# A change to a kernel

A Trainium2 kernel in raw Bass. Each change is traced through the code before it is run; then its result is given, and at the end why.

## The inputs

From the reference program:

~~~python
kernel_name = 'mk_cond_seq_d2_seqx_r4_2cb022'
~~~

The reference program's inputs, by name, type and shape:

~~~text
x: float32 [128, 64, 256]
cond_1024: float32 [128, 256]
mask_BxS_bf1: bool [128, 64]
L0_cond_g1_w: float32 [256, 256]
L0_cond_g1_b: float32 [256]
L0_cond_b1_w: float32 [256, 256]
L0_cond_b1_b: float32 [256]
L0_cond_a1_w: float32 [256, 256]
L0_cond_a1_b: float32 [256]
L0_cond_g2_w: float32 [256, 256]
L0_cond_g2_b: float32 [256]
L0_cond_b2_w: float32 [256, 256]
L0_cond_b2_b: float32 [256]
L0_cond_a2_w: float32 [256, 256]
L0_cond_a2_b: float32 [256]
L0_cond_ln1_g: float32 [256]
L0_cond_ln1_b: float32 [256]
L0_cond_ln2_g: float32 [256]
L0_cond_ln2_b: float32 [256]
L0_cond_qkv_w: float32 [256, 768]
L0_cond_qkv_b: float32 [768]
L0_cond_proj_w: float32 [256, 256]
L0_cond_proj_b: float32 [256]
L0_cond_fc1_w: float32 [256, 1024]
L0_cond_fc1_b: float32 [1024]
L0_cond_fc2_w: float32 [1024, 256]
L0_cond_fc2_b: float32 [256]
L1_cond_wq: float32 [256, 256]
L1_cond_bq: float32 [256]
L1_cond_wk: float32 [256, 256]
L1_cond_bk: float32 [256]
L1_cond_wv: float32 [256, 256]
L1_cond_bv: float32 [256]
L1_cond_wo: float32 [256, 256]
L1_cond_bo: float32 [256]
L1_cond_ln1_g: float32 [256]
L1_cond_ln1_b: float32 [256]
L1_cond_ada1_w: float32 [256, 512]
L1_cond_ada1_b: float32 [512]
L1_cond_ln2_g: float32 [256]
L1_cond_ln2_b: float32 [256]
L1_cond_ada2_w: float32 [256, 512]
L1_cond_ada2_b: float32 [512]
L1_cond_ff_w1: float32 [256, 1024]
L1_cond_ff_b1: float32 [1024]
L1_cond_ff_w2: float32 [1024, 256]
L1_cond_ff_b2: float32 [256]
~~~

## The kernel

This version passes the check below. Parts that the changes do not touch are left out, as marked.

~~~python
from contextlib import ExitStack
import concourse.bass as bass
from concourse import mybir
F32 = mybir.dt.float32
F32R = mybir.dt.float32r
U8 = mybir.dt.uint8
ALU = mybir.AluOpType
ACT = mybir.ActivationFunctionType
AX = mybir.AxisListType
P = 128
NB, S, D = 128, 64, 256
H, HD = 16, 16
FF = 4 * D
KC = D // P
MC = FF // P
TILE = 512
G = TILE // P
TB = TILE // S
NT = NB * S // TILE
NX, NJ = 2, 4
VB = HD + 1
VROW = H * VB
EPS = 1e-5
GATE = 0.1
SCORE_SCALE = HD ** -0.5
BIG = 2.0 ** 100
ROT = HD // 2
W_QKV, W_PROJ = 0, KC * 3 * D
# ... lines 29 to 35 stand in the diff
        def sb(name, shape, dt=F32):
            return ctx.enter_context(nc.sbuf_tensor(name, shape, dt))
        def bank(name):
            return ctx.enter_context(nc.psum_tensor(name, [P, 512], F32))
        def sem(name):
            return ctx.enter_context(nc.semaphore(name))
        x_tiles = t["x"].rearrange("b s d -> (b s) d").rearrange("(t g p) d -> t p g d", g=G, p=P)
        mid = nc.dram_tensor("mid", [NB * S, D], F32, kind="Internal").ap()
        mid_tiles = mid.rearrange("(t g p) d -> t p g d", g=G, p=P)
        out_tiles = out.rearrange("b s d -> (b s) d").rearrange("(t g p) d -> t p g d", g=G, p=P)
        gates = [nc.dram_tensor(f"gates{n}", [NB, D], F32, kind="Internal").ap() for n in range(2)]
        gbias = [nc.dram_tensor(f"gated_bias{n}", [NB, D], F32, kind="Internal").ap() for n in range(2)]
        gate_tiles = [g.rearrange("(t g b) d -> t b g d", g=G, b=2) for g in gates]
        gbias_tiles = [g.rearrange("(t g b) d -> t b g d", g=G, b=2) for g in gbias]
        mask_rows = nc.dram_tensor("mask_rows", [NB, S], F32, kind="Internal").ap()
        mask_tiles = mask_rows.rearrange("(t b) s -> t (b s)", b=TB)
        wgt = [sb("wgt_hi", [P, W_ALL], F32R), sb("wgt_lo", [P, W_ALL], F32R)]
        TE = G * D
        raw = sb("w_raw", [P, 2 * TE])
        def tokens(ap):
            return ap.rearrange("p (g d) -> p g d", g=G)
        x_buf = sb("x_in", [P, TE])
        x_in = tokens(x_buf[:, :])
        res_buf = sb("x_res", [P, TE])
        x_res = tokens(res_buf[:, :])
        zn_buf = sb("zn", [P, TE])
        zn = tokens(zn_buf[:, :])
        wm = sb("x1_bias", [P, 2 * TE])
        x1b, x1m = tokens(wm[:, 0:TE]), tokens(wm[:, TE:2 * TE])
        gate_buf = sb("gates", [P, 3 * TE])
        gate1, gbias1, gate2 = (tokens(gate_buf[:, n * TE:(n + 1) * TE]) for n in range(3))
        rot = sb("rotation", [P, 3 * TE])
        rot_sin, rot_swap, rot_sum = (rot[:, n * TE:(n + 1) * TE].rearrange("p (r n) -> p r n", r=KC) for n in range(3))
        exps = sb("exps", [P, 2, TILE])
        yb = [sb("y_hi", [P, KC, TILE], F32R), sb("y_lo", [P, KC, TILE], F32R)]
        zb = [sb("z_hi", [P, KC, TILE], F32R), sb("z_lo", [P, KC, TILE], F32R)]
        flat = [sb("q_flat", [P, G, KC, 2, P], F32R), sb("k_flat", [P, G, KC, 2, P], F32R)]
        qpad = [sb(f"q_pad{n}", [P, KC, 2, 2, NX, S], F32R) for n in range(2)]
        kpad = [sb(f"k_pad{n}", [P, KC, 2, NJ, P], F32R) for n in range(2)]
# ... lines 75 to 77 left out
        ot = [sb("ot_hi", [P, NX, P], F32R), sb("ot_lo", [P, NX, P], F32R)]
        hact = sb("hact", [P, 2, TILE])
        hb = [sb("h_hi", [P, 2, TILE], F32R), sb("h_lo", [P, 2, TILE], F32R)]
# ... lines 81 to 84 left out
        bo_bc = sb("bo_bc", [P, D])
        b2_bc = sb("b2_bc", [P, D])
        qk_bias = sb("qk_bias", [P, 2, 2 * KC])
        v_bias = sb("v_bias", [P, 2, NX])
        b1_col = sb("b1_col", [P, 2, MC])
# ... lines 90 to 102 left out
        rtab = sb("rtab", [P, 2, S])
        mrow = sb("mrow", [P, TILE], F32R)
        mean_w = sb("mean_w", [P, P], F32R)
        mask_u8 = sb("mask_u8", [P, S], U8)
# ... lines 107 to 110 left out
        mod_raw = [gate_buf[:, n * KC * D:(n + 1) * KC * D].rearrange("p (k n) -> p k n", k=KC) for n in range(6)]
        ada_raw = [rot[:, n * TE:(n + 1) * TE].rearrange("p (k n) -> p k n", k=KC) for n in range(2)]
        mask01 = exps[:, 0, 0:2 * S].rearrange("p (a s) -> p a s", a=2)
        mask_add = exps[:, 0, 2 * S:3 * S]
        bias_rows = exps[:, 1, :].rearrange("p (n d) -> p n d", n=2)
        cond_sb = hact[:, 0, 0:D]
# ... lines 117 to 120 left out
        B = [bank("B0"), bank("B1")]
        C = bank("C")
        Dk = [bank("D0"), bank("D1")]
        E = bank("E")
# ... lines 125 to 140 left out
        pe_yt, y_scaled, y_aff, y_hi, y_lo = sem("pe_yt"), sem("y_scaled"), sem("y_aff"), sem("y_hi"), sem("y_lo")
        pe_qk, qk_hi, qk_lo = sem("pe_qk"), sem("qk_hi"), sem("qk_lo")
# ... lines 143 to 147 left out
        pe_ot, ot_hi, ot_lo = sem("pe_ot"), sem("ot_hi"), sem("ot_lo")
        pe_proj, proj_gated, proj_read, xres_ready = sem("pe_proj"), sem("proj_gated"), sem("proj_read"), sem("xres_ready")
# ... lines 150 to 152 left out
        pe_zt, z_scaled, z_aff, z_hi, z_lo = sem("pe_zt"), sem("z_scaled"), sem("z_aff"), sem("z_hi"), sem("z_lo")
        pe_f1, gelu, h_hi, h_lo, pe_f2 = sem("pe_f1"), sem("gelu"), sem("h_hi"), sem("h_lo"), sem("pe_f2")
# ... lines 155 to 157 left out
        def upto(u, n, k):
            return u * n + k
# ... lines 160 to 169 left out
        def w_slice(part, base, width, k, lo, n):
            return wgt[part][:, base + k * width + lo:base + k * width + lo + n]
        W_PIECES = ("v", "qk00", "qk01", "qk10", "qk11")
        def qkv_piece(kind, region, turned):
            if kind == "v":
                return region[:, W_QKV:W_PROJ].rearrange("p (k n) -> p k n", k=KC)[:, :, 2 * D:3 * D]
            k, x = int(kind[2]), int(kind[3])
            part = region[:, W_QKV + k * 3 * D:W_QKV + k * 3 * D + 2 * D]
            if turned:
                return part.rearrange("p (n j d x) -> p n j d x", j=NJ, d=HD, x=NX)[:, :, :, :, x]
            return part.rearrange("p (n x j d) -> p n x j d", j=NJ, d=HD, x=NX)[:, :, x, :, :]
        W_AT = (None, slice(W_PROJ, W_FF1), slice(W_FF1, W_FF2), slice(W_FF2, W_ALL))
        def ff_piece(n, region, q):
            if n == 2:
                return region.rearrange("p (k n) -> p k n", k=KC)[:, :, 2 * q * P:2 * (q + 1) * P]
            return region[:, 2 * q * D:2 * (q + 1) * D]
        def w_source(n, layer):
            if n < 2:
                return raw[:, :] if n == 0 else raw[:, W_PROJ:W_FF1]
# ... lines 189 to 191 left out
        def by_seq(ap):
            return ap.rearrange("p (b s) -> p b s", s=S)
# ... lines 194 to 199 left out
        def value_views(pair, b, h):
            dst = vb[h * S:(h + 1) * S, 4 * pair + b:4 * pair + b + 3:2, :].rearrange(
                "p g (n e) -> p g n e", e=2 * VB)[:, :, :, h * VB:h * VB + HD]
            src = B[pair][b * S:(b + 1) * S, :].rearrange("p (g n h d) -> p g n h d", g=2, h=2, d=HD)[:, :, :, h, :]
            return dst, src
        def ones_view(h, lo, n):
            return vb[h * S:(h + 1) * S, lo:lo + n, :].rearrange("p b (n e) -> p b n e", e=2 * VB)[:, :, :, h * VB + HD]
        def head_rows(x):
            return E[:, 0:2 * P].rearrange("p (b x q) -> p b x q", b=2, x=NX)[:, :, x, :]
# ... lines 209 to 212 left out
        NSPREAD = 16 * (NX + NJ)
# ... lines 214 to 235 left out
        def _(sp):
            w = [{k[8:]: v for k, v in t.items() if k.startswith(f"L{n}_cond_")} for n in range(2)]
            def ld(done, dst, src, **kw):
                sp.dma_start(dst, src, **kw).then_inc(done, 16)
# ... lines 240 to 243 left out
            def ld_column(done, dst, vec, p=P):
                ld(done, dst, vec.rearrange("(c p) -> p c", p=p), allow_slow_non_contiguous=True)
            def columns(done, layer, n, mod_bias):
                for k, what in enumerate("gb"):
# ... lines 248 to 250 left out
            def projection(layer, proj_w):
                for c in range(KC):
                    ld(w_in[1], raw[c * half:(c + 1) * half, W_PROJ:W_FF1].rearrange("r (x n) -> r x n", x=NX),
                       proj_w[c * P:(c + 1) * P, :].rearrange("(x r) n -> r x n", x=NX))
            def qk_columns(layer, vecs):
                width = 2 * KC // len(vecs)
                for j in range(NJ):
                    for x in range(NX):
                        for n, vec in enumerate(vecs):
                            ld(bias_in[layer], qk_bias[32 * j + x:32 * (j + 1):NX, layer, n * width:(n + 1) * width],
                               vec.rearrange("(n x j d) -> x j d n", x=NX, j=NJ, d=HD)[x, j],
# ... lines 262 to 268 left out
            qkv = raw[:, W_QKV:W_PROJ].rearrange("p (k n) -> p k n", k=KC)
            def begin():
                ld(cond_in, cond_sb, t["cond_1024"])
                ld(x_loaded, x_in, x_tiles[0])
                for n, m in enumerate(("g1", "b1")):
# ... lines 274 to 276 left out
                qk_columns(0, [w[0]["qkv_b"][0:2 * D]])
                other_columns(0, w[0]["qkv_b"][2 * D:3 * D], w[0]["fc1_b"])
                projection(0, w[0]["proj_w"])
                for n, m in enumerate(("a1", "a2")):
# ... lines 281 to 284 left out
                for n, m in enumerate(("g2", "b2")):
# ... lines 286 to 288 left out
                ld(w_in[3], w_raw[2].rearrange("p (k n) -> p k n", k=MC), rows(w[0]["fc2_w"]))
# ... lines 290 to 299 left out
            def third():
                sp.wait_ge(w_lo[2], 4)
                for n in range(2):
                    ld(mods_in[2], ada_raw[n], rows(w[1][f"ada{n + 1}_w"]))
                    columns(mods_in[2], 1, n, [w[1][f"ada{n + 1}_b"][D:2 * D], w[1][f"ada{n + 1}_b"][0:D]])
# ... lines 305 to 311 left out
                for n, m in enumerate("qkv"):
                    ld(w_in[0], qkv[:, :, n * D:(n + 1) * D], rows(w[1]["w" + m]))
                projection(1, w[1]["wo"])
            def spread_keys(tile, g):
                wait_apart(sp, sp_passed, (pe_s, upto(tile, 2 * G, 2 * g - 2)))
                n = g % 2
                for j in range(NJ):
                    r = slice(32 * j, 32 * (j + 1))
                    sp.dma_start(kpad[n][r, :, :, j, :].rearrange("p c q n -> p (c q) n").bitcast(F32),
                                 flat[1][r, g, :, :, :].rearrange("p c q n -> p (c q) n").bitcast(F32))\
                      .then_inc(spread_in[n], 16)
            def spread_queries(tile, g):
                wait_apart(sp, sp_passed, (pe_s, upto(tile, 2 * G, 2 * g - 2)))
                n = g % 2
                for x in range(NX):
                    sp.dma_start(qpad[n][x:P:NX, :, :, :, x, :].rearrange("p c q b n -> p (c q b) n").bitcast(F32),
                                 flat[0][x:P:NX, g, :, :, :].rearrange("p c q (b n) -> p (c q b) n", b=2).bitcast(F32))\
                      .then_inc(spread_in[n], 16)
            def swap(tile, i):
                wait_apart(sp, sp_passed, (rot_sined, upto(tile - NT, 4, i + 1)), (rot_added, upto(tile - NT, 4, i - 1)))
                for e in range(2):
                    for x in range(NX):
                        sp.dma_start(rot_swap[2 * e + x:P:4, i % KC, :], rot_sin[2 * (1 - e) + x:P:4, i % KC, :])\
                          .then_inc(swapped[i], 16)
            def step(u, n, a, b, c, p):
                if b == 0:
                    wait_apart(sp, sp_passed, (proj_read, upto(u, G, 0)))
                    for h in range(2):
                        r = slice(h * S, (h + 1) * S)
                        sp.dma_start(gate1[r, :, :], gate_tiles[0][u, h].partition_broadcast(S)).then_inc(gate1_in, 16)
                        sp.dma_start(gbias1[r, :, :], gbias_tiles[0][u, h].partition_broadcast(S)).then_inc(gate1_in, 16)
# ... lines 343 to 354 left out
                if c == 0:
                    for h in range(2):
                        sp.dma_start(gate2[h * S:(h + 1) * S, :, :], gate_tiles[1][u - 1, h].partition_broadcast(S))\
# ... lines 358 to 366 left out
                if b == 0:
# ... lines 368 to 370 left out
                    for h in range(2):
                        sp.dma_start(x1b[h * S:(h + 1) * S, :, :], gbias_tiles[1][u, h].partition_broadcast(S))\
                          .then_inc(gbias2_in, 16)
                if known(u) and u == NT:
                    wait_apart(sp, sp_passed, (w_lo[1], 2), (w_lo[0], 2), (proj_read, upto(NT, G, 0)))
                    ld(w_in[2], w_source(2, 1).rearrange("p (k n) -> p k n", k=KC), rows(w[1]["ff_w1"]))
                    ld(w_in[3], w_source(3, 1).rearrange("p (k n) -> p k n", k=MC), rows(w[1]["ff_w2"]))
# ... lines 378 to 397 left out
        def _(pool):
            def begin():
# ... lines 400 to 406 left out
                for buf in kpad:
# ... lines 408 to 435 left out
            def hidden_low(tile, m):
                await_(pool, pe_f2, upto(tile, MC, m - 1))
                pool.wait_ge(h_hi, upto(tile, MC, m + 1))
                pool.tensor_tensor(hb[1][:, m % 2, :], hact[:, m % 2, :], hb[0][:, m % 2, :].bitcast(F32),
                                   ALU.subtract).then_inc(h_lo, 1)
            def bias_of(bias):
                return bias[:, :].rearrange("p (o d) -> p o d", o=1).to_broadcast([P, G, D])
# ... lines 443 to 459 left out
            def ones_columns(tile, pair):
# ... lines 461 to 463 left out
                for h in range(2):
                    src = maskT[h * S:(h + 1) * S, bass.ds((tile - NT) * TB + 4 * pair, 4)]
                    pool.tensor_copy(ones_view(h, 4 * pair, 4), src.rearrange("p (b o) -> p b o", o=1)
                                     .to_broadcast([S, 4, H // 2])).then_inc(v_ones, 1)
# ... lines 468 to 478 left out
            def step(u, n, a, b, c, p):
                if c is not None:
                    second_rstd(u - 1, G - 1)
                if p is not None:
                    hidden_low(u - 2, MC - 2)
                if c is not None:
                    x1_bias(u - 1, c)
                if p is not None:
                    hidden_low(u - 2, MC - 1)
# ... lines 488 to 527 left out
        def _(act):
            def high_piece(n, layer, q):
                act.wait_ge(w_in[n], 16 * (1 + layer))
                if layer == 1 and n == 2:
                    act.wait_ge(pe_f1, upto(NT - 1, MC, 2 * q + 2))
                elif layer == 1:
                    act.wait_ge(pe_f2, upto(NT - 1, MC, 2 * q + 2))
                nc.scalar.copy(ff_piece(n, wgt[0][:, W_AT[n]], q), ff_piece(n, w_source(n, layer), q)).then_inc(w_hi[n], 1)
            def high_weights(n, layer):
                act.wait_ge(w_in[n], 16 * ((1, 2)[n] if layer == 0 else 4))
                if n == 0:
                    for kind in W_PIECES:
                        ins = nc.scalar.copy(qkv_piece(kind, wgt[0], True), qkv_piece(kind, w_source(0, layer), False))
                    ins.then_inc(w_hi[0], 1)
# ... lines 542 to 549 left out
            def second():
                high_weights(1, 0)
                act.wait_ge(pe_gates, 1)
                nc.scalar.activation(hact[:, 1, :], C[:, :], ACT.Tanh).then_inc(gates_tanh, 1)
                for n in (2, 3):
                    for q in range(MC // 2):
# ... lines 556 to 582 left out
            def second_high(tile, pair):
                act.wait_ge(z_aff, upto(tile, 2, pair + 1))
                await_(act, pe_f1, upto(tile, MC, 0))
                nc.scalar.copy(pair_of(zb[0], pair), E[:, :].rearrange("p (c n) -> p c n", c=KC)).then_inc(z_hi, 1)
            def high_qk(tile, layer, i):
# ... lines 588 to 591 left out
                dst = flat[keys][:, :, c, 0, :]
                if layer == 0:
                    act.wait_ge(pe_qk, upto(tile, 4, i + 1))
                    col = KC * keys + c
                    nc.scalar.activation(dst, by_group(qk_bank(i)[:, :]), ACT.Identity,
                                         bias=qk_bias[:, 0, col:col + 1]).then_inc(qk_hi, 1)
                else:
                    act.wait_ge(rot_added, upto(tile - NT, 4, i + 1))
                    nc.scalar.copy(dst, by_group(rot_sum[:, c, :])).then_inc(qk_hi, 1)
            def values(tile, pair):
# ... lines 602 to 605 left out
                for b in range(2):
                    for h in range(2):
                        dst, src = value_views(pair, b, h)
                        nc.scalar.copy(dst, src).then_inc(v_moved, 1)
            def hidden(tile, layer, m):
                act.wait_ge(pe_f1, upto(tile, MC, m + 1))
                await_(act, h_lo, upto(tile, MC, m - 1))
                nc.scalar.activation(hact[:, m % 2, :], C[:, :], ACT.Gelu, bias=b1_col[:, layer, m:m + 1]).then_inc(gelu, 1)
            def hidden_high(tile, m):
                act.wait_ge(gelu, upto(tile, MC, m + 1))
                await_(act, pe_f2, upto(tile, MC, m - 1))
                nc.scalar.copy(hb[0][:, m % 2, :], hact[:, m % 2, :]).then_inc(h_hi, 1)
# ... lines 618 to 624 left out
            def high_heads(u, layer, g):
                act.wait_ge(pe_ot, upto(u, G, g + 1))
                await_(act, pe_proj, upto(u, G, g))
                for x in range(NX):
                    nc.scalar.activation(ot[0][:, x, :].rearrange("p (b q) -> p b q", b=2), head_rows(x), ACT.Identity,
                                         bias=v_bias[:, layer, x:x + 1]).then_inc(ot_hi, 1)
            def step(u, n, a, b, c, p):
                if p is not None:
                    hidden(u - 2, p, MC - 1)
                    hidden_high(u - 2, MC - 1)
# ... lines 635 to 644 left out
                if known(u) and u == NT:
                    act.wait_ge(pe_proj, upto(NT, G, 0))
# ... lines 647 to 661 left out
                if c is not None:
                    hidden(u - 1, c, 0)
                if b is not None:
                    high_heads(u, b, 1)
                if c is not None:
                    hidden_high(u - 1, 0)
                if c is not None:
                    hidden(u - 1, c, 1)
                    hidden_high(u - 1, 1)
# ... lines 671 to 676 left out
                if c is not None:
                    hidden(u - 1, c, 2)
# ... lines 679 to 682 left out
                if c is not None:
                    hidden_high(u - 1, 2)
                if a == 0:
                    high_qk(u + 1, 0, 0)
                if c is not None:
                    hidden(u - 1, c, 3)
# ... lines 689 to 694 left out
                if c is not None:
                    hidden_high(u - 1, 3)
                if a == 1:
                    high_qk(u + 1, 1, 0)
                if b is not None:
                    exponential(u, 3, 0)
                if a == 0:
                    high_qk(u + 1, 0, 2)
                if b is not None:
                    high_heads(u, b, 2)
                if a == 1:
                    high_qk(u + 1, 1, 1)
                if b is not None:
                    move_probs(u, 3, 0)
                    exponential(u, 3, 1)
                if a == 0:
                    high_qk(u + 1, 0, 3)
                if known(u) and u == NT:
                    high_piece(2, 1, 0)
                    high_piece(2, 1, 1)
                if c is not None:
                    hidden(u - 1, c, 4)
                if b is not None:
                    move_probs(u, 3, 1)
                if a == 1:
                    high_qk(u + 1, 1, 2)
                if c is not None:
                    hidden_high(u - 1, 4)
                if b is not None:
                    second_norm(u, 2)
                if a == 1:
                    high_qk(u + 1, 1, 3)
                if a is not None:
                    values(u + 1, 0)
                if c is not None:
                    hidden(u - 1, c, 5)
                    hidden_high(u - 1, 5)
                if b is not None:
                    high_heads(u, b, 3)
                if known(u) and u == NT:
# ... lines 735 to 740 stand in the diff
                if known(u) and u == NT:
                    high_piece(3, 1, 1)
                    high_piece(2, 1, 2)
                if n is not None:
                    first_norm(u + 2)
# ... lines 746 to 762 stand in the diff
            def modulations(dst, scale_w, shift_w):
                for k, src in enumerate((scale_w, shift_w)):
                    for c in range(KC):
                        for q in range(KC):
                            ins = nc.tensor.matmul(dst[:, (2 * k + c) * P:(2 * k + c + 1) * P],
                                                   src[:, q, c * P:(c + 1) * P], condT[:, q, :],
                                                   start=(q == 0), stop=(q == KC - 1))
                ins.then_inc(pe_mods, 1)
            def begin():
                pe.wait_ge(sem_ident, 2)
                pe.wait_ge(cond_in, 16)
                for k in range(KC):
                    ins = nc.tensor.transpose(E[:, k * P:(k + 1) * P], cond_sb[:, k * P:(k + 1) * P], ident[:, :])
                ins.then_inc(pe_cond, 1)
                pe.wait_ge(cond_turned, 1)
                pe.wait_ge(mods_in[0], 16 * 6)
                modulations(Dk[0], mod_raw[0], mod_raw[1])
            def second():
                pe.wait_ge(consts_ready, 2)
                pe.wait_ge(gates_in, 16 * 6)
                for n in range(2):
                    dst = C[:, n * D:(n + 1) * D]
                    for q in range(KC):
                        nc.tensor.matmul(dst, condT[:, q, :], mod_raw[4 + n][:, q, :], start=(q == 0), stop=False)
                    ins = nc.tensor.matmul(dst, ones[:, :], gate_row[:, n, :], start=False, stop=True)
                ins.then_inc(pe_gates, 1)
                pe.wait_ge(mods_in[1], 16 * 6)
                modulations(Dk[1], mod_raw[2], mod_raw[3])
                pe.wait_ge(mask_made, 3)
                nc.tensor.transpose(E[:, 0:P], mask01[:, :, :].rearrange("p a s -> p (a s)"), ident[:, :])\
                    .then_inc(pe_mask, 1)
                pe.wait_ge(mask_turned, 1)
                pe.wait_ge(w_lo[1], 1)
                pe.wait_ge(pad_zero, 4)
            def third():
                pe.wait_ge(mods_in[2], 16 * 10)
                pe.wait_ge(mod_done, 16)
                for n in range(2):
                    modulations(Dk[n], ada_raw[n][:, :, D:2 * D], ada_raw[n][:, :, 0:D])
                pe.wait_ge(mod_done, 32)
                pe.wait_ge(gates_tanh, 1)
                pe.wait_ge(w_lo[2], 4)
                pe.wait_ge(w_lo[3], 4)
            def first_turn(tile, pair, attn):
                pe.wait_ge(xn_ready, upto(tile, G, 2 * pair + 2))
                if attn is not None:
                    pe.wait_ge(*((s_sub, upto(tile - 1, 2 * G, 5)), (pv_norm, upto(tile - 1, 2 * G, 4)))[pair])
                for c in range(KC):
                    for g in range(2):
                        ins = nc.tensor.transpose(y_bank(pair)[:, (2 * c + g) * P:(2 * c + g + 1) * P],
                                                  x_in[:, 2 * pair + g, c * P:(c + 1) * P], ident[:, :])
                ins.then_inc(pe_yt, 1)
            def second_turn(tile, pair):
                pe.wait_ge(zn_ready, upto(tile, G, 2 * pair + 2))
                if pair == 0:
                    pe.wait_ge(proj_read, upto(tile, G, G))
                else:
                    pe.wait_ge(z_lo, upto(tile, 2, 1))
                for c in range(KC):
                    for g in range(2):
                        ins = nc.tensor.transpose(E[:, (2 * c + g) * P:(2 * c + g + 1) * P],
                                                  zn[:, 2 * pair + g, c * P:(c + 1) * P], ident[:, :])
                ins.then_inc(pe_zt, 1)
            def queries_keys(tile, layer, i, attn):
                c, keys = i % KC, i < KC
                if i == 0:
# ... lines 829 to 835 stand in the diff
                    pe.wait_ge(s_sub, upto(tile - 1, 2 * G, 6))
# ... lines 837 to 843 stand in the diff
                else:
                    pe.wait_ge(pv_norm, upto(tile - 1, 2 * G, 7 + pair))
# ... lines 846 to 852 stand in the diff
                    pe.wait_ge(spread_in[g % 2], upto(u, 2 * NSPREAD, (g // 2 + 1) * NSPREAD))
                    if layer == 1 and g == 0:
                        pe.wait_ge(mrow_in, upto(u - NT, 16, 16))
                await_(pe, s_sub, upto(u, 2 * G, 2 * g + b - 1))
                if g == 0 and known(u) and u == 0:
                    pe.wait_ge(*chunk_taken(u, 0, b))
                if g == G - 1 and a is not None:
                    pe.wait_ge(*chunk_taken(u + 1, a, b))
# ... lines 861 to 869 stand in the diff
                ins.then_inc(pe_s, 1)
            def turn_probs(u, g, b, a):
                if g == 0:
                    pe.wait_ge(v_moved, upto(u, 8, 4 * b + 4))
                else:
                    pe.wait_ge(pv_norm, upto(u, 2 * G, 2 * g + b - 1))
                if a is not None and g == 2 and b == 1:
                    pe.wait_ge(y_lo, upto(u + 1, 2, 2))
                if a is not None and g == 3:
                    pe.wait_ge(*chunk_taken(u + 1, a, 2 + b))
                pe.wait_ge(s_exp, upto(u, 2 * G, 2 * g + b + 1))
                for n in range(4):
                    ins = nc.tensor.transpose(B[b][:, n * P:(n + 1) * P], exps[:, b, n * P:(n + 1) * P], ident[:, :])
                ins.then_inc(pe_pt, 1)
            def weigh_values(u, layer, g, b):
                if b == 0 and g % 2 == 0:
                    pe.wait_ge(v_moved, upto(u, 8, 4 * (g // 2) + 4))
                    if layer == 1:
                        pe.wait_ge(v_ones, upto(u - NT, 4, 2 * (g // 2) + 2))
                pe.wait_ge(pt_moved, upto(u, 2 * G, 2 * g + b + 1))
                for c in range(KC):
                    for jp in range(2):
                        n = 2 * c + jp
                        moving = vb[:, 2 * g + b, c * 136:(c + 1) * 136].rearrange("p (x e) -> p x e", x=NX)[
                            :, :, jp * 34:(jp + 1) * 34]
                        ins = nc.tensor.matmul(B[b][:, n * 68:(n + 1) * 68], pt[:, b, n * P:(n + 1) * P], moving,
                                               start=True, stop=True)
                ins.then_inc(pe_pv, 1)
            def turn_heads(u, g, c):
                if g > 0:
                    pe.wait_ge(proj_read, upto(u, G, g))
                elif c is not None:
                    pe.wait_ge(z_lo, upto(u - 1, 2, 2))
                pe.wait_ge(pv_norm, upto(u, 2 * G, 2 * g + 2))
                for b in range(2):
                    ins = nc.tensor.transpose(E[:, b * P:(b + 1) * P], o_sb[:, b, :], ident[:, :])
                ins.then_inc(pe_ot, 1)
            def project(u, g):
                if g == 0 and known(u) and u == NT:
# ... lines 909 to 935 stand in the diff
                    scores(u, b, 0, 0, a)
                if c is not None:
                    second_turn(u - 1, 0)
                if b is not None:
                    scores(u, b, 0, 1, a)
                if p is not None:
                    back(u - 2, MC - 2)
                if b is not None:
                    scores(u, b, 1, 0, a)
                    turn_probs(u, 0, 0, a)
                    scores(u, b, 1, 1, a)
                    turn_probs(u, 0, 1, a)
                    weigh_values(u, b, 0, 0)
                    weigh_values(u, b, 0, 1)
                if c is not None:
                    second_turn(u - 1, 1)
                if p is not None:
                    back(u - 2, MC - 1)
                if b is not None:
                    turn_probs(u, 1, 0, a)
                    scores(u, b, 2, 0, a)
                    weigh_values(u, b, 1, 0)
                    turn_probs(u, 1, 1, a)
                    scores(u, b, 2, 1, a)
                    turn_heads(u, 0, c)
                    weigh_values(u, b, 1, 1)
                if c is not None:
                    hidden(u - 1, 0)
                if b is not None:
                    project(u, 0)
                if a is not None:
                    first_turn(u + 1, 0, b)
                    first_turn(u + 1, 1, b)
                if b is not None:
                    turn_heads(u, 1, c)
                if c is not None:
                    hidden(u - 1, 1)
                if b is not None:
                    project(u, 1)
                if c is not None:
                    back(u - 1, 0)
                    hidden(u - 1, 2)
# ... lines 978 to 980 left out
                if c is not None:
                    hidden(u - 1, 3)
# ... lines 983 to 1008 left out
                if c is not None:
                    hidden(u - 1, 4)
# ... lines 1011 to 1014 left out
                if c is not None:
                    hidden(u - 1, 5)
# ... lines 1017 to 1024 left out
                if c is not None:
                    hidden(u - 1, 6)
                if b is not None:
                    project(u, 3)
                if c is not None:
                    back(u - 1, 5)
                    hidden(u - 1, 7)
            program(pe, begin, second, third, step)
        @block.vector
        def _(dve):
            def low_weights(n, layer):
                dve.wait_ge(w_hi[n], layer + 1)
                if n == 0:
                    for kind in W_PIECES:
                        ins = nc.vector.tensor_tensor(qkv_piece(kind, wgt[1], True), qkv_piece(kind, w_source(0, layer), False),
                                                      qkv_piece(kind, wgt[0], True).bitcast(F32), ALU.subtract)
                    ins.then_inc(w_lo[0], 1)
# ... lines 1042 to 1048 left out
            def modulations(layer, n):
                done = 16 * layer + 8 * n
                for c in range(KC):
                    s_psum, t_psum = Dk[n][:, c * P:(c + 1) * P], Dk[n][:, (2 + c) * P:(3 + c) * P]
# ... lines 1053 to 1063 left out
            def begin():
# ... lines 1065 to 1067 left out
                nc.vector.tensor_copy(condT[:, :, :], E[:, 0:KC * P].rearrange("p (k b) -> p k b", k=KC))\
# ... lines 1069 to 1071 left out
                for buf in qpad:
# ... lines 1073 to 1077 left out
            def second():
# ... lines 1079 to 1095 left out
                nc.vector.tensor_copy(maskT[:, :], E[:, 0:P]).then_inc(mask_turned, 1)
                for n in (2, 3):
                    for q in range(MC // 2):
# ... lines 1099 to 1114 left out
            def scale_turned(tile, n, pair, src, turned, ready, done):
                view = src[:, :].rearrange("p (c b s) -> p c b s", c=KC, s=S)
                part = mod_tile[:, n, :, 0, 4 * pair:4 * pair + 4].rearrange("p c (b o) -> p c b o", o=1)\
                    .to_broadcast([P, KC, 4, S])
# ... lines 1119 to 1121 left out
            def shift_turned(tile, n, pair, src, scaled, done):
                view = src[:, :].rearrange("p (c b s) -> p c b s", c=KC, s=S)
                part = mod_tile[:, n, :, 1, 4 * pair:4 * pair + 4].rearrange("p c (b o) -> p c b o", o=1)\
                    .to_broadcast([P, KC, 4, S])
                dve.wait_ge(scaled, upto(tile, 2, pair + 1))
                nc.vector.tensor_tensor(view, view, part, ALU.add).then_inc(done, 1)
            def low_turned(tile, pair, src, dst, high, done):
                dve.wait_ge(high, upto(tile, 2, pair + 1))
                nc.vector.tensor_tensor(pair_of(dst[1], pair), src[:, :].rearrange("p (c n) -> p c n", c=KC),
                                        pair_of(dst[0], pair).bitcast(F32), ALU.subtract).then_inc(done, 1)
# ... lines 1132 to 1135 left out
            def y_low(tile, pair):
                low_turned(tile, pair, y_bank(pair), yb, y_hi, y_lo)
            def z_scale(tile, pair):
                scale_turned(tile, 1, pair, E, pe_zt, mod2_ready, z_scaled)
            def z_shift(tile, pair):
                shift_turned(tile, 1, pair, E, z_scaled, z_aff)
            def z_low(tile, pair):
                low_turned(tile, pair, E, zb, z_hi, z_lo)
# ... lines 1144 to 1151 left out
            def turned_by(tile, i, dst, which, done):
                c, keys = i % KC, i < KC
                col = KC * keys + c
                dve.wait_ge(pe_qk, upto(tile, 4, i + 1))
                nc.vector.scalar_tensor_tensor(out=by_seq(dst[:, c, :]), in0=by_seq(qk_bank(i)[:, :]),
                                               scalar=qk_bias[:, 1, col:col + 1],
                                               in1=rtab[:, which:which + 1, :].to_broadcast([P, TB, S]),
# ... lines 1159 to 1168 left out
            def maximum(u, g, b):
                dve.wait_ge(pe_s, upto(u, 2 * G, 2 * g + b + 1))
                nc.vector.tensor_reduce(mx[:, b, :], A[b][:, :].rearrange("p (h k) -> p h k", k=S), AX.X, ALU.max)\
                    .then_inc(s_max, 1)
            def subtract(u, g, b):
                dve.wait_ge(s_max, upto(u, 2 * G, 2 * g + b + 1))
                await_(dve, pe_pt, upto(u, 2 * G, 2 * g + b - 1))
                nc.vector.tensor_tensor(exps[:, b, :].rearrange("p (h k) -> p h k", k=S),
                                        A[b][:, :].rearrange("p (h k) -> p h k", k=S),
                                        mx[:, b, :].rearrange("p (h o) -> p h o", o=1).to_broadcast([P, 8, S]),
                                        ALU.subtract).then_inc(s_sub, 1)
            def sums_of(b):
                return B[b][:, 0:4 * 68].rearrange("p (n x j e) -> p n x j e", n=4, x=NX, e=VB)
# ... lines 1182 to 1185 left out
            def normalise_heads(u, g, b):
                await_(dve, pe_ot, upto(u, G, g))
                dve.wait_ge(pv_rden, upto(u, 2 * G, 2 * g + b + 1))
                for x in range(NX):
                    p = slice(x * 64, x * 64 + 64)
                    ins = nc.vector.tensor_tensor(
                        o_sb[p, b, :].rearrange("p (n j d) -> p n j d", n=4, j=2), sums_of(b)[p, :, x, :, 0:HD],
                        rden[p, b, :].rearrange("p (n j o) -> p n j o", n=4, o=1).to_broadcast([64, 4, 2, HD]), ALU.mult)
                ins.then_inc(pv_norm, 1)
            def low_heads(u, layer, g):
                dve.wait_ge(ot_hi, upto(u, 8, 2 * g + 2))
                for x in range(NX):
                    hi, lo = (ot[p][:, x, :].rearrange("p (b q) -> p b q", b=2) for p in range(2))
                    nc.vector.scalar_tensor_tensor(out=lo, in0=head_rows(x), scalar=v_bias[:, layer, x:x + 1],
                                                   in1=hi.bitcast(F32), op0=ALU.add, op1=ALU.subtract).then_inc(ot_lo, 1)
            def gate_heads(u, g):
                dve.wait_ge(pe_proj, upto(u, G, g + 1))
                if g == 0:
                    dve.wait_ge(gate1_in, upto(u, 64, 64))
                nc.vector.tensor_tensor(E[:, D:2 * D], E[:, D:2 * D], gate1[:, g, :], ALU.mult).then_inc(proj_gated, 1)
            def residual(u, layer, g):
                if layer == 0:
                    dve.wait_ge(proj_gated, upto(u, G, g + 1))
                else:
                    dve.wait_ge(pe_proj, upto(u, G, g + 1))
                if g == 0:
                    dve.wait_ge(xres_ready, upto(u, 1, 1))
                nc.vector.tensor_tensor(x_res[:, g, :], E[:, D:2 * D], x_res[:, g, :], ALU.add).then_inc(proj_read, 1)
# ... lines 1214 to 1219 left out
            def gate_output(tile, h):
                dve.wait_ge(pe_f2, upto(tile, MC, MC))
                dve.wait_ge(gate2_in, upto(tile, 32, 32))
                acc = Dk[h][:, :].rearrange("p (g d) -> p g d", g=2)
                nc.vector.tensor_tensor(acc, acc, gate2[:, 2 * h:2 * h + 2, :], ALU.mult).then_inc(f2_gated, 1)
            def output(tile, layer, h):
                if layer == 0:
                    dve.wait_ge(f2_gated, upto(tile, 2, h + 1))
                else:
                    dve.wait_ge(pe_f2, upto(tile, MC, MC))
                dve.wait_ge(x1_moved, upto(tile, 16, 16))
                acc = Dk[h][:, :].rearrange("p (g d) -> p g d", g=2)
                part = x1m[:, 2 * h:2 * h + 2, :]
                nc.vector.tensor_tensor(part, acc, part, ALU.add).then_inc(f2_read, 1)
            def step(u, n, a, b, c, p):
                if b is not None:
                    maximum(u, 0, 0)
                if c is not None:
                    z_scale(u - 1, 0)
                if b is not None:
                    subtract(u, 0, 0)
                    maximum(u, 0, 1)
                if c is not None:
                    z_shift(u - 1, 0)
                if b is not None:
                    subtract(u, 0, 1)
                    maximum(u, 1, 0)
                if c is not None:
                    z_low(u - 1, 0)
                if known(u) and u == NT:
                    low_weights(1, 1)
                if b is not None:
                    subtract(u, 1, 0)
                    maximum(u, 1, 1)
                    subtract(u, 1, 1)
                    reciprocals(u, 0, 0)
                    normalise_heads(u, 0, 0)
                    reciprocals(u, 0, 1)
                if c is not None:
                    z_scale(u - 1, 1)
                if b is not None:
                    normalise_heads(u, 0, 1)
                if c is not None:
# ... lines 1263 to 1274 stand in the diff
                    normalise_heads(u, 1, 0)
                    maximum(u, 2, 1)
                    low_heads(u, b, 0)
                    reciprocals(u, 1, 1)
                    subtract(u, 2, 0)
                    normalise_heads(u, 1, 1)
# ... lines 1281 to 1288 stand in the diff
                if b is not None:
                    second_aggregate(u, 0)
                    low_heads(u, b, 1)
                if a is not None:
                    y_shift(u + 1, 0)
                    y_scale(u + 1, 1)
                if b == 0:
                    gate_heads(u, 1)
                if a is not None:
                    y_shift(u + 1, 1)
                if b is not None:
                    residual(u, b, 1)
                if a is not None:
                    y_low(u + 1, 0)
                if b is not None:
                    second_statistics(u, 1)
                if a is not None:
                    y_low(u + 1, 1)
                if b is not None:
                    second_aggregate(u, 1)
                if known(u) and u == NT + 1:
                    low_piece(2, 1, 3)
                    low_piece(3, 1, 2)
                    low_piece(3, 1, 3)
                if a == 0:
                    low_qk(u + 1, 0)
                    low_qk(u + 1, 1)
                if a == 1:
                    sine(u + 1, 0)
                    cosine(u + 1, 0)
                    sine(u + 1, 1)
                    cosine(u + 1, 1)
                if b is not None:
                    reciprocals(u, 2, 0)
                    normalise_heads(u, 2, 0)
                    reciprocals(u, 2, 1)
                    normalise_heads(u, 2, 1)
# ... lines 1326 to 1344 left out
                if b is not None:
                    residual(u, b, 2)
# ... lines 1347 to 1359 left out
                if b is not None:
                    residual(u, b, 3)
# ... lines 1362 to 1378 left out
def rotary_table():
    import numpy as np
    inv = np.float32(1.0) / np.float32(10000.0) ** (np.arange(ROT, dtype=np.float32) / np.float32(ROT))
    angle = np.arange(S, dtype=np.float32)[:, None] * inv[None, :].astype(np.float32)
    d = np.arange(P) % (NX * HD) // NX
# ... lines 1384 to 1386 left out
def kernel(**inputs):
# ... lines 1388 to 1398 left out
    out = nc.dram_tensor("out", (NB, S, D), F32, kind="ExternalOutput").ap()
# ... lines 1400 to 1402 left out
~~~

## The check

Each version is built for the chip and then run in the instruction-level simulator with its race detector on. The run must end, and the outputs must be finite and agree with the reference within bounds. A version can fail by a data race, a semaphore race, a deadlock, NaN or inf, wrong values, a read of memory that it has not written, or a refusal by the build. The simulator fills memory that was never written with NaN and refuses most reads of bytes that still belong to an earlier tile. The race detector takes semaphore waits and drains, with what follows from them, as order. Queue order serves between TensorE's matmuls and transposes, except in the row-tile case below; on another engine it does not order a compute instruction's write after an earlier compute instruction's read, whatever the distance. It also counts as data races, when nothing orders them, two engines on one PSUM bank and 32-partition quadrant, reads included; two matmuls from different row tiles of one tiling mode into one bank and quadrant; and two Pool instructions in which different Q7 cores both read or both write the same 16 partitions, the cores being counted from each operand's start partition. A wait on an engine's compute instruction covers its earlier compute instructions. Most reads of SBUF or PSUM bytes last written under another tensor's name are refused, padding included.

## Change 1, to the kernel above

~~~diff
--- before.py
+++ after.py
@@ -29,7 +29,8 @@
 W_FF1 = W_PROJ + KC * D
 W_FF2 = W_FF1 + KC * FF
 W_ALL = W_FF2 + MC * D
-PASSES = ((0, 0), (1, 0), (0, 1))
+BY_WEIGHTS = ((0, 0), (1, 0), (0, 1))
+BY_TOKENS = ((0, 0), (0, 1), (1, 0))
 def build(nc, t, out):
     ctx = ExitStack()
     with ctx:
@@ -735,6 +736,9 @@
                     high_piece(3, 1, 0)
                 if a is not None:
                     values(u + 1, 1)
+                if c is not None:
+                    hidden(u - 1, c, 6)
+                    hidden_high(u - 1, 6)
                 if known(u) and u == NT - 2:
                     act.wait_ge(pe_v, upto(NT, 2, 0))
                     high_weights(0, 1)
@@ -746,17 +750,16 @@
                     first_columns(u + 2, n)
                 if b is not None:
                     second_columns(u, b)
-                if c is not None:
-                    hidden(u - 1, c, 6)
-                    hidden_high(u - 1, 6)
             program(act, begin, second, third, step)
         @block.tensor
         def _(pe):
-            def product(dst, pairs, first_start=True, last_stop=True, **kw):
-                todo = [(l[p], r[q]) for l, r in pairs for p, q in PASSES]
-                for n, (l, r) in enumerate(todo):
-                    ins = nc.tensor.matmul(dst, l, r, start=first_start and n == 0,
-                                           stop=last_stop and n == len(todo) - 1, **kw)
+            def product(dst, pairs, order, low=None):
+                for p, q in order:
+                    if low is not None and (p, q) == order[-1]:
+                        pe.wait_ge(*low)
+                    for n, (l, r) in enumerate(pairs):
+                        ins = nc.tensor.matmul(dst, l[p], r[q], start=(p, q) == order[0] and n == 0,
+                                               stop=(p, q) == order[-1] and n == len(pairs) - 1)
                 return ins
             def w(base, width, k, lo, n):
                 return [w_slice(p, base, width, k, lo, n) for p in range(2)]
@@ -829,7 +832,7 @@
                     if known(tile) and tile % NT == 0:
                         pe.wait_ge(w_lo[0], layer + 1)
                     pe.wait_ge(y_hi, upto(tile, 2, 2))
-                    pe.wait_ge(y_lo, upto(tile, 2, 2))
+                    pe.wait_ge(y_lo, upto(tile, 2, 1))
                 elif attn is None:
                     pass
                 elif i == 1:
@@ -837,7 +840,8 @@
                 else:
                     pe.wait_ge(pv_norm, upto(tile - 1, 2 * G, 3 + i))
                 product(qk_bank(i)[:, :], [(w(W_QKV, 3 * D, k, D * keys + c * P, P), [yb[q][:, k, :] for q in range(2)])
-                                           for k in range(KC)]).then_inc(pe_qk, 1)
+                                           for k in range(KC)], BY_WEIGHTS,
+                        (y_lo, upto(tile, 2, 2)) if i == 0 else None).then_inc(pe_qk, 1)
             def values(tile, layer, pair, attn):
                 if attn is None:
                     pe.wait_ge(*chunk_taken(tile, layer, 2 + pair))
@@ -846,7 +850,7 @@
                 for g in (2 * pair, 2 * pair + 1):
                     ins = product(B[pair][:, (g % 2) * D:(g % 2 + 1) * D],
                                   [([yb[p][:, k, g * P:(g + 1) * P] for p in range(2)], w(W_QKV, 3 * D, k, 2 * D, D))
-                                   for k in range(KC)])
+                                   for k in range(KC)], BY_TOKENS)
                 ins.then_inc(pe_v, 1)
             def scores(u, layer, g, b, a):
                 if b == 0:
@@ -861,9 +865,10 @@
                 s = slice((2 * g + b) * S, (2 * g + b + 1) * S)
                 for c in range(KC):
                     dst = A[b][:, c * 256:(c + 1) * 256]
-                    ins = product(dst, [([qpad[g % 2][:, c, p, b, :, :].rearrange("p x s -> p (x s)") for p in range(2)],
-                                         [kpad[g % 2][:, c, q, :, b * S:(b + 1) * S] for q in range(2)])],
-                                  last_stop=(layer == 0))
+                    for p, q in BY_WEIGHTS:
+                        ins = nc.tensor.matmul(dst, qpad[g % 2][:, c, p, b, :, :].rearrange("p x s -> p (x s)"),
+                                               kpad[g % 2][:, c, q, :, b * S:(b + 1) * S], start=(p, q) == (0, 0),
+                                               stop=layer == 0 and (p, q) == BY_WEIGHTS[-1])
                     if layer == 1:
                         row = mrow[:, s].rearrange("p (o s) -> p o s", o=1).to_broadcast([P, NJ, S])
                         ins = nc.tensor.matmul(dst, mean_w[:, :], row, start=False, stop=True)
@@ -909,27 +914,31 @@
                     pe.wait_ge(w_lo[1], 2)
                 pe.wait_ge(ot_hi, upto(u, 8, 2 * g + 2))
                 pe.wait_ge(ot_lo, upto(u, 8, 2 * g + 2))
-                product(E[:, D:2 * D], [([ot[p][:, x, :] for p in range(2)], w(W_PROJ, D, x, 0, D)) for x in range(NX)])\
-                    .then_inc(pe_proj, 1)
+                product(E[:, D:2 * D], [([ot[p][:, x, :] for p in range(2)], w(W_PROJ, D, x, 0, D)) for x in range(NX)],
+                        BY_TOKENS).then_inc(pe_proj, 1)
             def hidden(tile, m):
                 if known(tile) and tile == NT and m % 2 == 0:
                     pe.wait_ge(w_lo[2], 4 + m // 2 + 1)
                 if m == 0:
                     pe.wait_ge(z_hi, upto(tile, 2, 2))
-                    pe.wait_ge(z_lo, upto(tile, 2, 2))
                 await_(pe, gelu, upto(tile, MC, m))
-                product(C[:, :], [(w(W_FF1, FF, k, m * P, P), [zb[q][:, k, :] for q in range(2)]) for k in range(KC)])\
-                    .then_inc(pe_f1, 1)
+                product(C[:, :], [(w(W_FF1, FF, k, m * P, P), [zb[q][:, k, :] for q in range(2)]) for k in range(KC)],
+                        BY_WEIGHTS, (z_lo, upto(tile, 2, 2)) if m == 0 else None).then_inc(pe_f1, 1)
             def back(tile, m):
                 if known(tile) and tile == NT and m % 2 == 0:
                     pe.wait_ge(w_lo[3], 4 + m // 2 + 1)
                 if m == 0:
                     await_(pe, f2_read, upto(tile, 2, 0))
-                pe.wait_ge(h_lo, upto(tile, MC, m + 1))
-                for g in range(G):
-                    ins = product(Dk[g // 2][:, (g % 2) * D:(g % 2 + 1) * D],
-                                  [([hb[p][:, m % 2, g * P:(g + 1) * P] for p in range(2)], w(W_FF2, D, m, 0, D))],
-                                  first_start=(m == 0 and g % 2 == 0), last_stop=(m == MC - 1), skip_group_check=True)
+                pe.wait_ge(h_hi, upto(tile, MC, m + 1))
+                for parts in (BY_TOKENS[:2], BY_TOKENS[2:]):
+                    if parts == BY_TOKENS[2:]:
+                        pe.wait_ge(h_lo, upto(tile, MC, m + 1))
+                    for g in range(G):
+                        for p, q in parts:
+                            ins = nc.tensor.matmul(Dk[g // 2][:, (g % 2) * D:(g % 2 + 1) * D],
+                                                   hb[p][:, m % 2, g * P:(g + 1) * P], w_slice(q, W_FF2, D, m, 0, D),
+                                                   start=m == 0 and g % 2 == 0 and (p, q) == (0, 0),
+                                                   stop=m == MC - 1 and (p, q) == (1, 0), skip_group_check=True)
                 ins.then_inc(pe_f2, 1)
             def step(u, n, a, b, c, p):
                 if b is not None:
@@ -1263,12 +1272,15 @@
                     z_shift(u - 1, 1)
                 if p == 0:
                     gate_output(u - 2, 0)
+                if p == 1:
+                    output(u - 2, p, 0)
+                if c is not None:
+                    z_low(u - 1, 1)
+                if p == 0:
                     gate_output(u - 2, 1)
+                    output(u - 2, p, 0)
                 if p is not None:
-                    output(u - 2, p, 0)
                     output(u - 2, p, 1)
-                if c is not None:
-                    z_low(u - 1, 1)
                 if b is not None:
                     reciprocals(u, 1, 0)
                     maximum(u, 2, 0)
@@ -1281,8 +1293,8 @@
                 if b == 0:
                     gate_heads(u, 0)
                 if b is not None:
+                    residual(u, b, 0)
                     subtract(u, 2, 1)
-                    residual(u, b, 0)
                     second_statistics(u, 0)
                 if a is not None:
                     y_scale(u + 1, 0)
~~~

### Trace

1. Hunks in order.
 - Constants: `PASSES` becomes `BY_WEIGHTS` (same triples) and `BY_TOKENS`.
 - ACT step: `hidden`/`hidden_high` 6 move up to just after `values(u + 1, 1)` (C, hact, hb[0]; gelu, h_hi).
 - `product`: pass loop outside, pairs inside, optional late wait `low`.
 - `queries_keys`: y_lo count 2 falls to 1 up front; count 2 goes before the last pass of i = 0 (qk_bank, yb).
 - `values`: `BY_TOKENS`.
 - `scores`: matmuls written out (A banks).
 - `project`: `BY_TOKENS` (E). `hidden`: z_lo wait moves to the last pass (C, zb). `back`: h_hi first, h_lo before the low pass (D0, D1, hb).
 - DVE: `z_low(u - 1, 1)` moves ahead of part of the output work (E, Dk, f2_gated, f2_read); `residual(u, b, 0)` moves before `subtract(u, 2, 1)`.

2. `product` flags, run by hand for `hidden`, KC = 2, `BY_WEIGHTS`. The six matmuls are (0,0)k0 start, (0,0)k1, (1,0)k0, (1,0)k1, then the wait, (0,1)k0, (0,1)k1 stop. There is one start and one stop on one destination, and the same six products are summed. In `values` each half of a B bank finishes its group before the next start clears the bank's bits; the Trainium skill says a clear leaves data in place, so the finished half survives. Every printed call passes an order, and no printed use of `PASSES` remains.

3. Which operand is low in the last pass? In `queries_keys` and `hidden` the left is the weight and the right is yb or zb. (0,1) takes `r[1]`, the low half, after `low`. (0,0) and (1,0) take only `r[0]`, covered by y_hi or z_hi count 2. Weight low halves are covered by the w_lo waits. `values` and `project` use low tokens under other passes: `project` keeps its ot_hi and ot_lo waits, and `values` needs y_lo 2, already waited inside i = 0 of `queries_keys` on the same queue. The placing of those calls in the step is left out, but the yb hazard would need values ahead of the first chunk.

4. Does the weaker y_lo wait expose a PSUM bank? `first_turn` takes its banks after s_sub 5 (entry 4, A[0]) and pv_norm 4 (entry 3, B[1]), so the y banks appear to be A[0] and B[1]. `queries_keys` waits s_sub 6 for i = 1 (A[1]) and pv_norm 5, 6 for i = 2, 3 (B[0], B[1]); thus i = 0 goes to A[0]. Its early writes collide with `y_low(·, 0)` unless that read is finished: `y_lo, upto(tile, 2, 1)` covers exactly that. `y_low(·, 1)` still reads B[1], another bank. B[1] is next written by i = 3 or by `turn_probs(2, 1)`, the latter with its own `y_lo, upto(u + 1, 2, 2)`; i = 3 follows the wait inside i = 0. Closed.

5. Does the late z_lo in `hidden` expose E? `hidden` writes C. The E writers after `z_low(1)` are `turn_heads(u, 0, c)`, which has `z_lo, upto(u - 1, 2, 2)`, and a later `second_turn`, which comes behind `hidden` on the queue. zb[1] is rewritten only after z_hi, which awaits `pe_f1, upto(tile, MC, 0)`, so all eight products of the earlier tile are over. No gap.

6. `back`, m = 0: g0 (0,0) start on D0, g0 (0,1), g1 (0,0) no start, g1 (0,1), g2 start on D1, and so on; then the h_lo wait and (1,0) for g 0..3. The start on D0 precedes every other write there, so g1's columns have clear bits and are overwritten first, then added. m = 1..6 add. m = 7 stops on (1,0) for each g. hb[0] needs h_hi m+1, hb[1] needs h_lo m+1; both are waited. hb[0] reuse by `hidden_high(m)` waits pe_f2 m-1, raised by the last low matmul, so the earlier matmuls are covered as TensorE completes in order. The group check stays skipped.

7. `scores`: layer 0 stops at (0,1); layer 1 leaves it open and the mean_w matmul stops it. This matches the removed call operand for operand.

8. ACT move: can `hidden_high(6)` block something it needs? The moved pair waits pe_f1 7 (in `hidden(6)`) and pe_f2 5 (in `hidden_high(6)`; backs 0 to 4). On PE, `hidden(u - 1, 6)`, `project(u, 3)`, `back(u - 1, 5)` are printed in a row, so back 4 stands before hidden 6 if backs run in order. PE hidden 6 needs gelu 6, from ACT `hidden(…, 5)` earlier. The ACT items now behind it are weight pieces, `first_norm(u + 2)` and the column work. At u = NT the piece `high_piece(2, 1, 2)` waits pe_f1 6 of tile NT-1, reached before hidden 6. The matching DVE low pieces already had to follow `normalise_heads(u, 3)`, because ACT reaches them only after `high_heads(u, b, 3)`. Pool's order around `hidden_low(4)` is left out; nothing printed ties it to those items.

9. hact slot 0 in that move: `hidden(6)` awaits h_lo 5, so Pool's reading of m = 4 is over, and Pool itself waited h_hi 5, which covers ACT's own read. Closed.

10. DVE tail, p = 0: gate(0), z_low(1), gate(1), output(0), output(1). f2_gated reaches 2t+1 then 2t+2; output h waits 2t+h+1, so each accumulator write is ordered before its read. p = 1: output(0), z_low(1), output(1), each waiting pe_f2 and x1_moved. Could `z_low` stall on delayed outputs? Its z_hi needs z_aff 2, made by the preceding `z_shift`, plus older pe_f1. The next writer of Dk, `back(u - 1, 0)`, awaits f2_read of both halves. No cycle is printed.

11. `residual(u, b, 0)` ahead of `subtract(u, 2, 1)`: does project 0 need s_sub 6? For b = 0, `gate_heads(u, 0)` already waited pe_proj 1 before that subtract. For b = 1 the wait is new there, but the PE path is the same: scores(2,1), turn_heads 0, weigh_values(1,1), hidden 0, project 0. It needs `low_heads(u, b, 0)`, earlier on DVE, s_max-free scores, and ACT's head and probability work on the same list. A[1] stays held until the subtract, and PE's `queries_keys` i = 1 waits s_sub 6, after project 0. The `xres_ready` producer is left out; no printed dependence runs from s_sub 6 to it. E's reader is released by proj_read before `turn_heads` 1 rewrites E.

12. Weighing: no buffer is new, the sums are unchanged, and every narrowed wait still covers its first reader. The riskiest new access is the early write of A[0] by i = 0, closed by `pe.wait_ge(y_lo, upto(tile, 2, 1))`. What remains is a cycle through unprinted Pool or ACT order, for which nothing printed speaks. The forecast is a pass.

Verdict before the run: it passes the check (chance of passing: 86 in 100).

### Result

The version passed the check. It also gave the right result on a Trainium2 chip.

## Why change 1 passed

A near version failed with a data race:

~~~text
PsumBankConflict: PSUM bank conflict (core 0): PE WRITE(E) and the earlier DVE READ(E) both use PSUM bank 7, partitions 0-31, and nothing orders them: the earlier instruction is DVE instruction #90 and engine PE is only synchronized with DVE instructions through #83.
[cut]
~~~

From that version to this one:

~~~diff
--- before.py
+++ after.py
@@ -914,6 +914,7 @@
                     pe.wait_ge(w_lo[1], 2)
                 pe.wait_ge(ot_hi, upto(u, 8, 2 * g + 2))
+                pe.wait_ge(ot_lo, upto(u, 8, 2 * g + 2))
                 product(E[:, D:2 * D], [([ot[p][:, x, :] for p in range(2)], w(W_PROJ, D, x, 0, D)) for x in range(NX)],
-                        BY_TOKENS, (ot_lo, upto(u, 8, 2 * g + 2))).then_inc(pe_proj, 1)
+                        BY_TOKENS).then_inc(pe_proj, 1)
             def hidden(tile, m):
                 if known(tile) and tile == NT and m % 2 == 0:
~~~

The place that could most easily have broken is `project`. It writes `E[:, D:2 * D]`, while `low_heads` on VectorE reads `head_rows(x)` from `E[:, 0:2 * P]`. The columns are disjoint but the bank is the same. The Trainium skill states the rule: two engines must not be on one PSUM bank and 32-partition quadrant at once, even at disjoint columns.

The kept line `pe.wait_ge(ot_lo, upto(u, 8, 2 * g + 2))` stands before the first matmul. Both `low_heads` instructions of group g raise `ot_lo`, so the wait holds the first write until those reads have finished. `ot_hi` does the same for ScalarE's reads in `high_heads`.

The near version passed that wait to `product` as `low`, so it came only before the last pass, (1, 0). As data this was enough, since (0, 0) and (0, 1) take only `ot[0]`. As bank order it was not: the early passes wrote E while VectorE could still read it. The message shows this: PE WRITE(E) against DVE READ(E), instruction #90, with PE synchronized only through #83. The message does not name the instructions; the read is likely in `low_heads`.

The late waits that remain differ: `hidden` writes C while `z_low` reads E, i = 0 of `queries_keys` keeps an early `y_lo` count of 1, and the `h_lo` that `back` awaits late is raised by Pool's `hidden_low`, which touches only SBUF.

The trace in hindsight. The forecast was right, but the deciding place was passed over. Step 3 notes that "`project` keeps its ot_hi and ot_lo waits" only as data order; that the `ot_lo` wait also keeps `project` off bank E during `low_heads` is never said. Step 4 applies the right rule, to the y banks.

Step 5 is false in "The E writers after `z_low(1)` are `turn_heads(u, 0, c)` [...] and a later `second_turn`": `project(u, 0)` also writes E, behind `turn_heads` on the queue.

Step 4 inferred the `y_bank` and `qk_bank` maps. Step 8 assumed that the backs run in order, and left Pool's order open; step 11 left the `xres_ready` producer open. The pass shows no deadlock from the moved ACT and DVE calls.

To carry over. When a wait for a low half is moved later inside a product, check not only which matmul reads that half but also whether the same semaphore kept the product's first PSUM write off a bank another engine was still reading, disjoint columns included.
